# A change to a kernel

A Trainium2 kernel in Tile for eight cores. Each change is traced through the code before it is run; then its result is given, and at the end why.

## The inputs

From the reference program:

~~~python
kernel_name = 'mk_recurrent_d1_jaxref_r8_b64d6f'
~~~

The reference program's inputs, by name, type and shape, before any split over the cores:

~~~text
L0_attn_hidden_states: bfloat16 [4, 512, 256]
L0_attn_W_qkv: bfloat16 [256, 8192]
L0_attn_W_z: bfloat16 [256, 4096]
L0_attn_W_b: bfloat16 [256, 32]
L0_attn_W_a: bfloat16 [256, 32]
L0_attn_conv_w: bfloat16 [8192, 4]
L0_attn_dt_bias: bfloat16 [32]
L0_attn_A_log: bfloat16 [32]
L0_attn_norm_w: bfloat16 [128]
L0_attn_W_out: bfloat16 [4096, 256]
L0_ffn_W_router: bfloat16 [8, 256]
L0_ffn_W_sgate: bfloat16 [1, 256]
L0_ffn_Ws_gate_up: bfloat16 [256, 1408]
L0_ffn_Ws_down: bfloat16 [704, 256]
L0_ffn_We_gate_up: bfloat16 [8, 256, 352]
L0_ffn_We_down: bfloat16 [8, 176, 256]
~~~

## The kernel

This version passes the check below.

~~~python
import ml_dtypes
import numpy as np
import concourse.bass as bass
import concourse.tile as tile
from concourse import mybir
BF = mybir.dt.bfloat16
F32 = mybir.dt.float32
ACT = mybir.ActivationFunctionType
ALU = mybir.AluOpType
AX = mybir.AxisListType
NEG = -30000.0
G_FLOOR = -100.0
def input_shard_spec():
    return {
        "L0_attn_hidden_states": (("core_a", "core_b"), None, None),
        "L0_attn_W_z": (None, "hbm"),
        "L0_attn_W_b": (None, "hbm"),
        "L0_attn_W_a": (None, "hbm"),
        "L0_attn_dt_bias": ("hbm",),
        "L0_attn_A_log": ("hbm",),
        "L0_attn_W_out": ("hbm", None),
    }
def _consts():
    bf = ml_dtypes.bfloat16
    ident = np.eye(128, dtype=np.float32)
    mask = np.where(np.arange(128)[None, :] >= np.arange(128)[:, None], 0.0, NEG)
    ones = np.ones((128, 128), np.float32)
    sel = np.zeros((128, 2, 16), np.float32)
    for r in range(96):
        sel[r, (r // 16) % 2, r % 16] = 1.0
    cb = np.concatenate(
        [ident, np.tile(mask, (1, 4)), ones / 128.0, sel.reshape(128, -1)], axis=1
    ).astype(bf)
    tri = (np.arange(128)[:, None] <= np.arange(128)[None, :]).astype(np.float32)
    cf = np.concatenate([tri, np.ones((128, 128), np.float32)], axis=1).astype(np.float32)
    return cb, cf
def kernel(tc: tile.TileContext, ins: dict, outs: list) -> None:
    nc = tc.nc
    ins = {k: v[tuple(slice(None) for _ in v.shape)] for k, v in ins.items()}
    x = ins["L0_attn_hidden_states"]
    Wqkv = ins["L0_attn_W_qkv"]
    Wz = ins["L0_attn_W_z"]
    out = outs[0][:, :, :]
    cb_np, cf_np = _consts()
    cb_d = nc.inline_tensor(cb_np, name="cbtab")
    cf_d = nc.inline_tensor(cf_np, name="cftab")
    pid = nc.partition_id()
    half = nc.snap(pid & 1) if hasattr(nc, "snap") else pid & 1
    V, S, G, T, Q = nc.vector, nc.scalar, nc.gpsimd, nc.tensor, nc.sync
    with (
        tc.sbuf_pool(name="per", bufs=1) as per,
        tc.sbuf_pool(name="rot", bufs=2) as rot,
        tc.psum_pool(name="bulk", bufs=3) as bkp,
        tc.psum_pool(name="inv", bufs=2) as ivp,
        tc.psum_pool(name="rec", bufs=3) as rcp,
    ):
        def ms(shape=(128, 512), dt=F32):
            return bkp.tile(list(shape), dt, name="bkps", tag="bkps")
        pjt = ms
        def iv(shape):
            return ivp.tile(list(shape), F32, name="ivps", tag="ivps")
        def rc(shape=(128, 4, 128)):
            return rcp.tile(list(shape), F32, name="rcps", tag="rcps")
        ro = rc
        def drain(gen):
            for _ in gen:
                pass
        def weave(*parts):
            live = list(parts)
            while live:
                for it in list(live):
                    for _ in range(it[1]):
                        if next(it[0], live) is live:
                            live.remove(it)
                            break
        xt = per.tile([128, 4, 256], BF, name="xt", tag="xt")
        Q.dma_start(out=xt[:], in_=x[0].rearrange("(c p) d -> p c d", p=128))
        cw_d = ins["L0_attn_conv_w"].flatten().rearrange("(t f) -> t f", f=512)
        cwr = per.tile([32, 512], BF, name="cwr")
        Q.dma_start(out=cwr[0:8, :], in_=cw_d[bass.ds(half * 8, 8), :])
        Q.dma_start(out=cwr[8:16, :], in_=cw_d[bass.ds(half * 8 + 16, 8), :])
        Q.dma_start(out=cwr[16:32, :], in_=cw_d[bass.ds(half * 16 + 32, 16), :])
        cb = per.tile([128, cb_np.shape[1]], BF, name="cb")
        S.dma_start(out=cb[:], in_=cb_d[:, :])
        cf = per.tile([128, 256], F32, name="cf")
        S.dma_start(out=cf[:], in_=cf_d[:, :])
        ident = cb[:, 0:128]
        mask4 = cb[:, 128:640]
        ones = cb[:, 640:768]
        def selg(h):
            return cb[0:96, 768 + h:769 + h].broadcast_to([96, 128])
        def seln(h):
            return cb[0:96, 784 + h:785 + h].broadcast_to([96, 128])
        tri = cf[:, 0:128]
        onesf = cf[:, 128:256]
        wab = per.tile([128, 2, 32], BF, name="wab")
        S.dma_start(out=wab[:, :, 0:16], in_=ins["L0_attn_W_a"].rearrange("(k p) h -> p k h", p=128))
        S.dma_start(out=wab[:, :, 16:32], in_=ins["L0_attn_W_b"].rearrange("(k p) h -> p k h", p=128))
        dtb = per.tile([128, 2, 16], BF, name="dtb")
        S.dma_start(out=dtb[:, 0, :], in_=ins["L0_attn_dt_bias"][None, :].broadcast_to([128, 16]))
        S.dma_start(out=dtb[:, 1, :], in_=ins["L0_attn_A_log"][None, :].broadcast_to([128, 16]))
        nw = per.tile([128, 1], BF, name="nw")
        S.dma_start(out=nw[:], in_=ins["L0_attn_norm_w"][:, None])
        Wqkv_r = Wqkv.rearrange("(k p) n -> p k n", p=128)
        Wz_r = Wz.rearrange("(k p) n -> p k n", p=128)
        def wload(src):
            a = rot.tile([128, 2, 512], BF, name="w", bufs=3)
            Q.dma_start(out=a[:], in_=src)
            return a
        def wqkv(base, n):
            return wload(Wqkv_r[:, :, bass.ds(half * n + base, 512)])
        mhalf = per.tile([128, 16], F32, name="mhalf")
        G.memset(mhalf[:], -0.5)
        zrow = per.tile([1, 128], BF, name="zrow")
        G.memset(zrow[:], 0.0)
        I32 = mybir.dt.int32
        def rsqrt(dst, src, n, nm):
            it = rot.tile([128, n], I32, name=f"rq_i{nm}")
            a = rot.tile([128, n], F32, name=f"rq_a{nm}")
            V.tensor_scalar(it[:], src.bitcast(I32), 1, None, op0=ALU.logical_shift_right)
            V.tensor_scalar(it[:], it[:], -1.0, 1597463007.0, op0=ALU.mult, op1=ALU.add)
            yv = it[:].bitcast(F32)
            for k in range(3):
                V.tensor_tensor(a[:], yv, yv, op=ALU.mult)
                V.scalar_tensor_tensor(a[:], a[:], -0.5, src, op0=ALU.mult, op1=ALU.mult)
                V.scalar_tensor_tensor(yv if k < 2 else dst, a[:], 1.5, yv, op0=ALU.add, op1=ALU.mult)
        warm = rot.tile([128, 512], BF, name="warm", tag="sq")
        G.memset(warm[:].bitcast(mybir.dt.uint32), 0)
        for i in range(3):
            p = ms()
            for j in range(4):
                T.matmul(p[:], warm[:, 0:128], warm[:], start=(j == 0), stop=(j == 3))
        def layernorm(src, n, nm):
            st = per.tile([128, n, 6], F32, name=f"st{nm}")
            mv = per.tile([128, n, 2], F32, name=f"mv{nm}")
            for c in range(n):
                V.bn_stats(out=st[:, c, :], in_=src[:, c, :])
                V.bn_aggr(out=mv[:, c, :], in_=st[:, c, :])
            rs = per.tile([128, n], F32, name=f"rs{nm}")
            V.tensor_scalar(rs[:], mv[:, :, 1], 1e-5, None, op0=ALU.add)
            rv = per.tile([128, n], F32, name=f"rv{nm}")
            G.tensor_tensor(rv[:], rs[:], mhalf[:, 0:n], op=ALU.pow)
            return mv, rv
        def transpose_to(dst_fn, src, n):
            for k in range(2):
                tp = ms((128, n * 128), BF)
                for c in range(n):
                    T.transpose(tp[:, c * 128:(c + 1) * 128], src[:, c, k * 128:(k + 1) * 128], ident)
                V.tensor_copy(dst_fn(k), tp[:])
        cwT = per.tile([128, 4, 32], BF, name="cwT")
        tp = ms((128, 4, 32), BF)
        for tap in range(4):
            T.transpose(tp[:, tap, :], cwr[:].rearrange("p (c t) -> p t c", t=4)[:, tap, :], ident[0:32, 0:32])
        V.tensor_copy(cwT[:], tp[:])
        mv, rs = layernorm(xt, 4, "a")
        xn = per.tile([128, 4, 256], BF, name="xn", tag="xn")
        for c in range(4):
            V.tensor_scalar(xn[:, c, :], xt[:, c, :], mv[:, c, 0:1], rs[:, c:c + 1], op0=ALU.subtract, op1=ALU.mult)
        xnT = per.tile([128, 2, 512], BF, name="xnT")
        transpose_to(lambda k: xnT[:, k, :], xn, 4)
        def project(w, t0, dve=(3,)):
            tiles = []
            for i in range(4):
                m = rot.tile([128, 515], BF, name="mx", bufs=5)
                dg = rot.tile([128, 4, 128], BF, name="dg", bufs=4)
                p = ms()
                for k in range(2):
                    T.matmul(p[:], w[:, k, i * 128:(i + 1) * 128], xnT[:, k, :], start=(k == 0), stop=(k == 1))
                G.affine_select(out=dg[:], in_=cwT[:, :, t0 + i:t0 + i + 1].broadcast_to([128, 4, 128]), pattern=[[0, 4], [-1, 128]],
                                compare_op=ALU.is_equal, fill=0.0, base=0, channel_multiplier=1)
                G.memset(m[:, 0:3], 0.0)
                if i not in dve:
                    S.activation(m[:, 3:515], p[:], ACT.Copy)
                else:
                    V.tensor_copy(m[:, 3:515], p[:])
                tiles.append((m, dg))
                yield m, dg
        def conv_channel(mdg, dst):
            m, dg = mdg
            o = ms()
            for tap in range(4):
                T.matmul(o[:], dg[:, tap, :], m[:, tap:tap + 512], start=(tap == 0), stop=(tap == 3))
            S.activation(dst, o[:], ACT.Silu)
        def conv_token(tiles, dst):
            for c in range(4):
                p = ms()
                for i in range(4):
                    m, dg = tiles[i]
                    for tap in range(4):
                        T.matmul(p[:, i * 128:(i + 1) * 128], m[:, c * 128 + tap:c * 128 + tap + 128], dg[:, tap, :], start=(tap == 0), stop=(tap == 3))
                S.activation(dst(c), p[:], ACT.Silu)
        K = []
        for g in range(2):
            K.append([rot.tile([128, 8, 512], BF, name="Dp"), rot.tile([128, 8, 384], BF, name="EB"), rot.tile([128, 32, 128], BF, name="N")])
        kraw = [rot.tile([128, 4, 512], BF, name="kraw", tag="kq") for g in range(2)]
        abps = ms((128, 4, 32))
        for c in range(4):
            for k in range(2):
                T.matmul(abps[:, c, :], xnT[:, k, c * 128:(c + 1) * 128], wab[:, k, :], start=(k == 0), stop=(k == 1))
        ab = per.tile([128, 4, 32], F32, name="ab")
        V.tensor_tensor(ab[:, :, 0:16], abps[:, :, 0:16], dtb[:, 0:1, :].broadcast_to([128, 4, 16]), op=ALU.add)
        V.tensor_scalar(ab[:, :, 16:32], abps[:, :, 16:32], -1.0, None, op0=ALU.mult)
        sp = per.tile([128, 4, 32], F32, name="sp")
        S.activation(sp[:], ab[:], ACT.Softplus)
        eA = per.tile([128, 16], F32, name="eA")
        S.activation(eA[:], dtb[:, 1, :], ACT.Exp)
        for i, mdg in enumerate(project(wqkv(2048, 1024), 8, dve=(0, 1, 2, 3))):
            conv_channel(mdg, kraw[0][:, i, :])
        gt = per.tile([128, 4, 16], F32, name="gt")
        V.tensor_tensor(gt[:], sp[:, :, 0:16], eA[:, None, :].broadcast_to([128, 4, 16]), op=ALU.mult)
        V.tensor_scalar(gt[:], gt[:], -1.0, G_FLOOR, op0=ALU.mult, op1=ALU.max)
        gps = ms((128, 2, 64))
        gt2 = gt[:].rearrange("p c h -> p (c h)")
        T.matmul(gps[:, 0, :], tri, gt2, start=True, stop=True)
        T.matmul(gps[:, 1, :], onesf, gt2, start=True, stop=True)
        GG = per.tile([128, 2, 4, 16], F32, name="GG")
        V.tensor_copy(GG[:, 0].rearrange("p c h -> p (c h)"), gps[:, 0, :])
        eGn = per.tile([128, 4, 16], BF, name="eGn")
        eGC = per.tile([128, 4, 16], F32, name="eGC")
        V.tensor_copy(eGC[:].rearrange("p c h -> p (c h)"), gps[:, 1, :])
        V.tensor_tensor(GG[:, 1], sp[:, :, 16:32], GG[:, 0], op=ALU.add)
        V.tensor_scalar(GG[:, 1], GG[:, 1], -1.0, None, op0=ALU.mult)
        G3 = per.tile([128, 4, 3, 2, 16], BF, name="G3")
        GGv = GG[:].rearrange("p k c h -> p c k h")
        res = per.tile([128, 4, 2, 16], F32, name="res")
        V.tensor_copy(G3[:, :, 0], GGv)
        V.tensor_tensor(res[:], GGv, G3[:, :, 0], op=ALU.subtract)
        V.tensor_copy(G3[:, :, 1], res[:])
        V.tensor_tensor(res[:], res[:], G3[:, :, 1], op=ALU.subtract)
        V.tensor_copy(G3[:, :, 2], res[:])
        T96 = per.tile([96, 512], BF, name="T96")
        tp = ms((96, 512), BF)
        for c in range(4):
            T.transpose(tp[:, c * 128:(c + 1) * 128], G3[:, c].rearrange("p s k h -> p (s k h)"), ident)
        V.tensor_copy(T96[:], tp[:])
        dcol = per.tile([128, 16, 4], BF, name="dcol")
        marks = {}
        def decay(g, Dp, EB):
            for hl in range(8):
                h = 8 * g + hl
                d = pjt()
                T.matmul(d[:], selg(h), T96[:], start=True, stop=False)
                for c in range(4):
                    T.matmul(d[:, c * 128:(c + 1) * 128], T96[:, c * 128:(c + 1) * 128], seln(h), start=False, stop=False, skip_group_check=True)
                T.matmul(d[:], ident, mask4, start=False, stop=True)
                S.activation(Dp[:, hl, :], d[:], ACT.Exp)
                e = pjt((128, 384))
                T.matmul(e[:], selg(h), T96[:, 128:512], start=True, stop=True)
                S.activation(EB[:, hl, :], e[:], ACT.Exp)
                yield
            V.tensor_copy(dcol[:, 8 * g:8 * g + 8, :], Dp[:].rearrange("p h (c t) -> p h c t", c=4)[:, :, :, 127])
        kT = [per.tile([128, 4, 512], BF, name=f"kT{g}") for g in range(2)]
        ktok = [per.tile([128, 4, 512], BF, name=f"ktok{g}") for g in range(2)]
        epsq = per.tile([128, 4, 8], F32, name="epsq")
        T64 = per.tile([128, 32, 64], BF, name="T64")
        G.memset(T64[0:64].rearrange("p u t -> p (u t)").bitcast(mybir.dt.uint32), 0)
        def sumsq(srcT, E):
            sp_ = ms((128, 4, 4))
            for h in range(4):
                sq = rot.tile([128, 512], BF, name="sq")
                if E is V:
                    V.tensor_tensor(sq[:], srcT[:, h, :], srcT[:, h, :], op=ALU.mult)
                else:
                    S.activation(sq[:], srcT[:, h, :], ACT.Square)
                for c in range(4):
                    T.matmul(sp_[:, c, h:h + 1], sq[:, c * 128:(c + 1) * 128], ones[:, 0:1], start=True, stop=True)
            return sp_
        def keys(gs):
            n = len(gs)
            kr = rot.tile([128, n, 4, 4], F32, name="kr")
            rk = rot.tile([128, n, 16], F32, name="rk")
            for i, g in enumerate(gs):
                V.tensor_scalar(kr[:, i], sumsq(kraw[g], V)[:], 128.0, 1e-6, op0=ALU.mult, op1=ALU.add)
            rsqrt(rk[:].rearrange("p g c -> p (g c)"), kr[:].rearrange("p g c h -> p (g c h)"), 16 * n, "k")
            for i, g in enumerate(gs):
                E = S if g else V
                for h in range(4):
                    tp = ms((128, 512), BF)
                    for c in range(4):
                        T.transpose(tp[:, c * 128:(c + 1) * 128], kraw[g][:, h, c * 128:(c + 1) * 128], ident)
                    for c in range(4):
                        o_, i_, r_ = ktok[g][:, c, h * 128:(h + 1) * 128], tp[:, c * 128:(c + 1) * 128], rk[:, i, c * 4 + h:c * 4 + h + 1]
                        if c < 2 and g:
                            S.activation(o_, i_, ACT.Copy, scale=r_)
                        else:
                            V.tensor_scalar(o_, i_, r_, None, op0=ALU.mult)
            for g in gs:
                for h in range(4):
                    tp = ms((128, 512), BF)
                    for c in range(4):
                        T.transpose(tp[:, c * 128:(c + 1) * 128], ktok[g][:, c, h * 128:(h + 1) * 128], ident)
                    if g:
                        S.activation(kT[g][:, h, :], tp[:], ACT.Copy)
                    else:
                        V.tensor_copy(kT[g][:, h, :], tp[:])
            for g in gs:
                Dp, N = K[g][0], K[g][2]
                for c in range(4):
                    p = ms((128, 4, 1, 128))
                    for kh in range(4):
                        kk = kT[g][:, kh, c * 128:(c + 1) * 128]
                        T.matmul(p[:, kh, 0, :], kk, kk, start=True, stop=True)
                    ks = rot.tile([128, 4, 1, 128], BF, name="ks")
                    if g:
                        S.activation(ks[:], p[:], ACT.Copy, scale=-1.0)
                    else:
                        V.tensor_scalar(ks[:], p[:], -1.0, None, op0=ALU.mult)
                    Nv = N[:].rearrange("p (k v c) t -> p c k v t", c=4, v=2)
                    Dv = Dp[:].rearrange("p (k v) (c t) -> p c k v t", c=4, v=2)
                    marks["k", g] = V.tensor_tensor(Nv[:, c], ks[:].broadcast_to([128, 4, 2, 128]), Dv[:, c], op=ALU.mult)
        def phase_q(g, Dp, EB):
            qT = rot.tile([128, 4, 512], BF, name="qT", tag="kq")
            for i, mdg in enumerate(project(wqkv(g * 512, 1024), 4 * g)):
                conv_channel(mdg, qT[:, i, :])
            qss = sumsq(qT, S)
            V.tensor_scalar(epsq[:, :, 4 * g:4 * g + 4], qss[:], 128.0 * 1.28e-4, 1.28e-10, op0=ALU.mult, op1=ALU.add)
            for kh in range(4):
                V.tensor_tensor(EB[:, 2 * kh:2 * kh + 2, :], EB[:, 2 * kh:2 * kh + 2, :], qT[:, kh:kh + 1, 128:512].broadcast_to([128, 2, 384]), op=ALU.mult)
            Dv = Dp[:].rearrange("p (k v) (c t) -> p c k v t", c=4, v=2)
            for c in range(4):
                p = ms((128, 4, 1, 128))
                for kh in range(4):
                    T.matmul(p[:, kh, 0, :], kT[g][:, kh, c * 128:(c + 1) * 128], qT[:, kh, c * 128:(c + 1) * 128], start=True, stop=True)
                ks = rot.tile([128, 4, 1, 128], BF, name="ks")
                S.activation(ks[:], p[:], ACT.Copy)
                G.tensor_tensor(Dv[:, c, 0:1], ks[:, 0:1].broadcast_to([128, 1, 2, 128]), Dv[:, c, 0:1], op=ALU.mult)
                V.tensor_tensor(Dv[:, c, 1:4], ks[:, 1:4].broadcast_to([128, 3, 2, 128]), Dv[:, c, 1:4], op=ALU.mult)
        def phase_v(g):
            vt = [rot.tile([128, 1024], BF, name="vtok", bufs=8) for _ in range(4)]
            gz = rot.tile([128, 8, 512], BF, name="gz")
            for n in range(2):
                tiles = list(project(wqkv(4096 + n * 512 + g * 1024, 2048), 16 + 8 * g + 4 * n))
                conv_token(tiles, lambda c: vt[c][:, n * 512:n * 512 + 512])
            for h in range(8):
                if h % 4 == 0:
                    w = wload(Wz_r[:, :, (8 * g + h) * 128:(8 * g + h) * 128 + 512])
                p = ms()
                for k in range(2):
                    T.matmul(p[:], w[:, k, (h % 4) * 128:(h % 4) * 128 + 128], xnT[:, k, :], start=(k == 0), stop=(k == 1))
                S.activation(gz[:, h, :], p[:], ACT.Silu)
            return vt, gz
        def invert(Ns):
            def big(dt=BF):
                return rot.tile([128, 2, 32, 32], dt, name="big4", tag="big4", bufs=5) if dt == BF else \
                    rot.tile([128, 2, 2, 16, 16], dt, name="big4", tag="big4", bufs=5)
            L = big()
            for g in range(2):
                for q in range(4):
                    s = slice(32 * q, 32 * q + 32)
                    V.transpose(out=L[s, g], in_=Ns[g][s, :, s].rearrange("p u t -> p t u"))
            T16 = big(F32)
            T16f = T16[:].rearrange("p g b t c -> p (g b) t c")
            NLb = rot.tile([128, 2, 2, 16, 16], BF, name="NLb", bufs=1)
            NLf = NLb[:].rearrange("p g b t c -> p (g b) t c")
            for b in range(2):
                V.tensor_copy(NLb[:, :, b], L[:, :, 16 * b:16 * b + 16, 16 * b:16 * b + 16])
            V.tensor_copy(T16[:], NLb[:])
            V.memset(T16[:].rearrange("p g b t c -> p (g b) (t c)")[:, :, 0::17], 1.0)
            pr_ = rot.tile([128, 4, 64], F32, name="prd", bufs=1)
            X = rot.tile([128, 2, 16, 16], F32, name="X", bufs=1)
            px = rot.tile([128, 2, 16, 16], F32, name="px", bufs=1)
            XR = ((V, 5, 16), (G, 0, 5))
            for E, r0, r1 in XR:
                E.tensor_copy(X[:, :, r0:r1], L[:, :, 16 + r0:16 + r1, 0:16])
            for m in range(0, 16):
                if 0 < m < 15:
                    r = 15 - m
                    pv = pr_[:, :, 0:r * m].rearrange("p b (i c) -> p b i c", c=m)
                    V.tensor_tensor(pv, NLf[:, :, m + 1:16, m:m + 1].broadcast_to([128, 4, r, m]),
                                    T16f[:, :, m:m + 1, 0:m].broadcast_to([128, 4, r, m]), op=ALU.mult)
                    V.tensor_tensor(T16f[:, :, m + 1:16, 0:m], T16f[:, :, m + 1:16, 0:m], pv, op=ALU.add)
                if m > 0:
                    for E, r0, r1 in XR:
                        n = r1 - r0
                        E.tensor_tensor(px[:, :, r0:r1, 0:m], L[:, :, 16 + r0:16 + r1, m:m + 1].broadcast_to([128, 2, n, m]),
                                        T16[:, :, 0, m:m + 1, 0:m].broadcast_to([128, 2, n, m]), op=ALU.mult)
                        E.tensor_tensor(X[:, :, r0:r1, 0:m], X[:, :, r0:r1, 0:m], px[:, :, r0:r1, 0:m], op=ALU.add)
            for m in range(0, 15):
                r = 15 - m
                for E, c0, c1 in XR:
                    n = c1 - c0
                    E.tensor_tensor(px[:, :, 0:r, c0:c1], NLb[:, :, 1, m + 1:16, m:m + 1].broadcast_to([128, 2, r, n]),
                                    X[:, :, m:m + 1, c0:c1].broadcast_to([128, 2, r, n]), op=ALU.mult)
                    E.tensor_tensor(X[:, :, m + 1:16, c0:c1], X[:, :, m + 1:16, c0:c1], px[:, :, 0:r, c0:c1], op=ALU.add)
            for b in range(2):
                V.tensor_copy(L[:, :, 16 * b:16 * b + 16, 16 * b:16 * b + 16], T16[:, :, b])
            V.tensor_copy(L[:, :, 16:32, 0:16], X[:])
            Tcs, TTcs = big(), big()
            for g in range(2):
                N, Tc, TTc = Ns[g], Tcs[:, g], TTcs[:, g]
                V.transpose(out=TTc.rearrange("p u t -> p t u"), in_=L[:, g])
                V.transpose(out=Tc.rearrange("p u c -> p c u"), in_=L[:, g].rearrange("p t c -> p c t"))
                Y = rot.tile([128, 32, 32], BF, name="Y", bufs=1)
                for ub in range(2):
                    us = slice(16 * ub, 16 * ub + 16)
                    y0, y1 = iv((128, 16, 32)), iv((128, 16, 32))
                    for i in range(16):
                        u = 16 * ub + i
                        T.matmul(y0[32:64, i, :], N[0:32, u, 32:64], Tc[0:32, u, :], start=True, stop=True)
                    for i in range(16):
                        u = 16 * ub + i
                        T.matmul(y1[96:128, i, :], N[64:96, u, 96:128], Tc[64:96, u, :], start=True, stop=True)
                    S.activation(Y[32:64, us, :], y0[32:64], ACT.Copy)
                    V.tensor_copy(Y[96:128, us, :], y1[96:128])
                    z0, z1, zz = iv((128, 16, 32)), iv((128, 16, 32)), iv((128, 16, 32))
                    for i in range(16):
                        u = 16 * ub + i
                        T.matmul(z0[0:32, i, :], Y[32:64, u, :], TTc[32:64, u, :], start=True, stop=True)
                    for i in range(16):
                        u = 16 * ub + i
                        T.matmul(z1[64:96, i, :], Y[96:128, u, :], TTc[96:128, u, :], start=True, stop=True)
                    for i in range(16):
                        u = 16 * ub + i
                        T.matmul(zz[32:64, i, :], TTc[32:64, u, :], Y[32:64, u, :], start=True, stop=True)
                    if ub == 0:
                        for q in range(4):
                            sl = slice(32 * q, 32 * q + 32)
                            if q % 2:
                                G.tensor_copy(N[sl, :, sl], TTc[sl])
                            else:
                                S.activation(N[sl, :, sl], TTc[sl], ACT.Copy)
                        G.tensor_copy(T64[0:32, :, 0:32], Tc[0:32])
                        G.tensor_copy(T64[32:64, :, 32:64], Tc[32:64])
                    S.activation(N[0:32, us, 32:64], z0[0:32], ACT.Copy)
                    S.activation(N[64:96, us, 96:128], z1[64:96], ACT.Copy)
                    V.tensor_copy(T64[32:64, us, 0:32], zz[32:64])
                for ub in range(4):
                    us = slice(8 * ub, 8 * ub + 8)
                    y = iv((128, 8, 64))
                    for i in range(8):
                        u = 8 * ub + i
                        T.matmul(y[64:128, i, :], N[0:64, u, 64:128], T64[0:64, u, :], start=True, stop=True)
                    S.activation(T64[64:128, us, :], y[64:128], ACT.Copy)
                    z = iv((128, 8, 64))
                    for i in range(8):
                        u = 8 * ub + i
                        T.matmul(z[0:64, i, :], T64[64:128, u, :], N[64:128, u, 64:128], start=True, stop=True)
                    V.tensor_copy(N[0:64, us, 64:128], z[0:64])
        spart = per.tile([128, 4, 256], BF, name="spart", tag="xn")
        def recur(K, Vs):
            Sprev = [None] * 4
            quads = [(g, b) for g in range(2) for b in range(2)]
            def psum(g, shape=(128, 4, 128)):
                return rc(shape) if g == 0 else iv(shape)
            def scaled(dst, c, col):
                for g in range(2):
                    G.tensor_tensor(dst[:, 8 * g:8 * g + 8, :].rearrange("p (k v) d -> p k v d", v=2),
                                    ktok[g][:, c].rearrange("p (k o d) -> p k o d", k=4, o=1).broadcast_to([128, 4, 2, 128]),
                                    col[:, 8 * g:8 * g + 8].rearrange("p (k v o) -> p k v o", v=2, o=1).broadcast_to([128, 4, 2, 128]), op=ALU.mult)
            def wide():
                return rot.tile([128, 16, 128], BF, name="big4", tag="big4", bufs=5)
            def prep(c):
                kd = kt = None
                if c < 3:
                    kd = wide()
                    scaled(kd, c, dcol[:, :, c])
                if c > 0:
                    ke = wide()
                    scaled(ke, c, eGn[:, c, :])
                    kt = wide()
                    for g, b in quads:
                        p = psum(g)
                        for h in range(4):
                            T.matmul(p[:, h, :], ke[:, 8 * g + 4 * b + h, :], K[g][2][:, (4 * b + h) * 4 + c, :], start=True, stop=True)
                        S.activation(kt[:, 8 * g + 4 * b:8 * g + 4 * b + 4, :], p[:], ACT.Copy)
                return kd, kt
            def finish(c, vps, ogs):
                ogc = rot.tile([128, 16, 128], BF, name="ogc", bufs=1)
                frs = []
                for g in range(2):
                    vs = rot.tile([128, 8], F32, name="vs")
                    V.tensor_tensor(vs[:].rearrange("p (k v) -> p k v", v=2), vps[g][:].rearrange("p (k v) -> p k v", v=2),
                                    epsq[:, c, 4 * g:4 * g + 4, None].broadcast_to([128, 4, 2]), op=ALU.add)
                    fr = rot.tile([128, 8], BF, name="fr")
                    G.tensor_tensor(fr[:], vs[:], mhalf[:, 0:8], op=ALU.pow)
                    frs.append(fr)
                yield
                for n, (g, b) in enumerate(quads):
                    fb = psum(g)
                    for h in range(4):
                        T.matmul(fb[:, h, :], frs[g][:, 4 * b + h:4 * b + h + 1].broadcast_to([128, 128]), ident, start=True, stop=True)
                    V.tensor_tensor(ogc[:, 4 * n:4 * n + 4, :], ogs[n][:], fb[:], op=ALU.mult)
                yield
                sps = rc((128, 256))
                for h in range(16):
                    T.matmul(sps[:], ogc[:, h, :], wo[:, h, :], start=(h == 0), stop=(h == 15))
                S.activation(spart[:, c, :], sps[:], ACT.Copy)
                yield
            pend = None
            nxt = prep(0)
            for c in range(4):
                cs = slice(c * 128, (c + 1) * 128)
                kd, kt = nxt
                Wt = []
                for n, (g, b) in enumerate(quads):
                    w = psum(g)
                    for h in range(4):
                        hh = 4 * b + h
                        T.matmul(w[:, h, :], K[g][2][:, hh * 4 + c, :], Vs[g][0][c][:, hh * 128:(hh + 1) * 128], start=True, stop=(c == 0))
                        if c > 0:
                            T.matmul(w[:, h, :], kt[:, 8 * g + hh, :], Sprev[n][:, h, :], start=False, stop=True)
                    W = rot.tile([128, 4, 128], BF, name="W", bufs=5)
                    S.activation(W[:], w[:], ACT.Copy)
                    Wt.append(W)
                old = list(Sprev)
                if c < 3:
                    for n, (g, b) in enumerate(quads):
                        s = psum(g)
                        for h in range(4):
                            T.matmul(s[:, h, :], kd[:, 8 * g + 4 * b + h, :], Wt[n][:, h, :], start=True, stop=True)
                        Sn = rot.tile([128, 4, 128], BF, name=f"S{n}")
                        if c == 0:
                            S.activation(Sn[:], s[:], ACT.Copy)
                        else:
                            for h in range(4):
                                hh = 8 * g + 4 * b + h
                                V.scalar_tensor_tensor(Sn[:, h, :], Sprev[n][:, h, :], eGC[:, c, hh:hh + 1], s[:, h, :], op0=ALU.mult, op1=ALU.add)
                        Sprev[n] = Sn
                if pend is not None:
                    next(pend)
                    next(pend)
                if c < 3:
                    nxt = prep(c + 1)
                if pend is not None:
                    next(pend)
                ogs, vps = [], []
                for g in range(2):
                    o2s = []
                    for b in range(2):
                        n, h0 = 2 * g + b, 4 * b
                        o = psum(g)
                        for h in range(4):
                            if c > 0:
                                T.matmul(o[:, h, :], old[n][:, h, :], K[g][1][:, h0 + h, (c - 1) * 128:c * 128], start=True, stop=False)
                            T.matmul(o[:, h, :], Wt[n][:, h, :], K[g][0][:, h0 + h, cs], start=(c == 0), stop=True)
                        o2 = rot.tile([128, 512], BF, name="o2", bufs=2)
                        S.activation(o2[:], o[:].rearrange("p h t -> p (h t)"), ACT.Square)
                        og_ = rot.tile([128, 4, 128], BF, name="og_", bufs=5)
                        V.tensor_tensor(og_[:], o[:], Vs[g][1][:, h0:h0 + 4, cs], op=ALU.mult)
                        o2s.append(o2)
                        ogs.append(og_)
                    vp_ = psum(g, (128, 8))
                    for h in range(8):
                        T.matmul(vp_[:, h:h + 1], o2s[h // 4][:, (h % 4) * 128:(h % 4 + 1) * 128], ones[:, 0:1], start=True, stop=True)
                    vps.append(vp_)
                pend = finish(c, vps, ogs)
            for _ in pend:
                pass
        def router():
            mvf, rsf = layernorm(xf_in, 2, "f")
            xf32 = per.tile([128, 2, 256], F32, name="xf32", tag="xt")
            for c in range(2):
                V.tensor_scalar(xf32[:, c, :], xf_in[:, c, :], mvf[:, c, 0:1], rsf[:, c:c + 1], op0=ALU.subtract, op1=ALU.mult)
            xfh = per.tile([128, 2, 256], BF, name="xfh", tag="xfh")
            V.tensor_copy(xfh[:], xf32[:])
            xfl = per.tile([128, 2, 256], BF, name="xfl")
            V.tensor_tensor(xfl[:], xf32[:], xfh[:], op=ALU.subtract)
            xfT = per.tile([128, 2, 256], BF, name="xfT")
            transpose_to(lambda k: xfT[:, k, :], xfh, 2)
            xflT = per.tile([128, 2, 256], BF, name="xflT")
            transpose_to(lambda k: xflT[:, k, :], xfl, 2)
            rtT = per.tile([128, 2, 9], BF, name="rtT")
            tp = ms((128, 2, 16), BF)
            for k in range(2):
                T.transpose(tp[:, k, 0:9], rt[:, k * 128:(k + 1) * 128], ident[0:9, 0:9])
            V.tensor_copy(rtT[:], tp[:, :, 0:9])
            lg = ms((128, 2, 16))
            for c in range(2):
                n = 0
                for src in (xfT, xflT):
                    for k in range(2):
                        T.matmul(lg[:, c, 0:9], src[:, k, c * 128:(c + 1) * 128], rtT[:, k, :], start=(n == 0), stop=(n == 3))
                        n += 1
            lgs = per.tile([128, 2, 9], F32, name="lgs")
            V.tensor_copy(lgs[:], lg[:, :, 0:9])
            top8 = per.tile([128, 2, 8], F32, name="top8")
            pr = per.tile([128, 2, 8], F32, name="pr")
            cmb = per.tile([128, 2, 9], F32, name="cmb")
            rsum = per.tile([128, 2], F32, name="rsum")
            for c in range(2):
                V.max(out=top8[:, c, :], in_=lgs[:, c, 0:8])
                V.tensor_scalar(pr[:, c, :], lgs[:, c, 0:8], top8[:, c, 0:1], None, op0=ALU.subtract)
            S.activation(pr[:], pr[:], ACT.Exp)
            S.activation(cmb[:, :, 8], lgs[:, :, 8], ACT.Tanh, scale=0.5)
            V.tensor_scalar(cmb[:, :, 8], cmb[:, :, 8], 0.5, 0.5, op0=ALU.mult, op1=ALU.add)
            V.tensor_reduce(out=rsum[:], in_=pr[:], axis=AX.X, op=ALU.add)
            V.reciprocal(rsum[:], rsum[:])
            for c in range(2):
                V.scalar_tensor_tensor(cmb[:, c, 0:8], lgs[:, c, 0:8], top8[:, c, 1:2], pr[:, c, :], op0=ALU.is_ge, op1=ALU.mult)
                V.tensor_scalar(cmb[:, c, 0:8], cmb[:, c, 0:8], rsum[:, c:c + 1], None, op0=ALU.mult)
            cmbh = per.tile([128, 2, 9], BF, name="cmbh")
            V.tensor_copy(cmbh[:], cmb[:])
            return xfT, cmbh
        def ffn(res):
            xfT, cmbh = route
            cmbB = rot.tile([128, 9, 2, 128], BF, name="cmbB", tag="kq")
            for e0, n in ((0, 2), (2, 2), (4, 2), (6, 2), (8, 1)):
                p = pjt((128, 2, 2, 128))
                for e in range(n):
                    for c in range(2):
                        T.matmul(p[:, e, c, :], cmbh[:, c, e0 + e:e0 + e + 1].broadcast_to([128, 128]), ident, start=True, stop=True)
                S.activation(cmbB[:, e0:e0 + n], p[:, 0:n], ACT.Copy)
            wgu_s = ins["L0_ffn_Ws_gate_up"].rearrange("(k p) (u n) -> p k u n", p=128, u=2)
            wgu_e = ins["L0_ffn_We_gate_up"].rearrange("e (k p) (u n) -> e p k u n", p=128, u=2)
            facc = rc((128, 2, 256))
            T.matmul(facc[:].rearrange("p c d -> p (c d)"), zrow[:], mask4[0:1, :], start=True, stop=False, skip_group_check=True)
            res.append(facc)
            yield
            for e in range(12):
                wg = rot.tile([128, 2, 2, 176], BF, name="wg", tag="w", bufs=3)
                wd = rot.tile([88, 2, 256], BF, name="wd", tag="sq")
                if e < 4:
                    for k in range(2):
                        Q.dma_start(out=wg[:, k], in_=wgu_s[:, k, :, e * 176:(e + 1) * 176])
                    dn = ins["L0_ffn_Ws_down"][e * 176:(e + 1) * 176, :]
                    col = 8
                else:
                    Q.dma_start(out=wg[:], in_=wgu_e[e - 4])
                    dn = ins["L0_ffn_We_down"][e - 4]
                    col = e - 4
                Q.dma_start(out=wd[:], in_=dn.rearrange("(i p) n -> p i n", p=88))
                pg, pu = pjt((88, 2, 256)), pjt((88, 2, 256))
                for u, p in ((0, pg), (1, pu)):
                    for i in range(2):
                        for k in range(2):
                            T.matmul(p[:, i, :], wg[:, k, u, i * 88:i * 88 + 88], xfT[:, k, :], start=(k == 0), stop=(k == 1))
                sg = rot.tile([88, 2, 256], BF, name="sg", tag="ks")
                S.activation(sg[:], pg[:], ACT.Silu)
                V.tensor_tensor(sg[:], sg[:], cmbB[0:88, col:col + 1].rearrange("p o c t -> p o (c t)").broadcast_to([88, 2, 256]), op=ALU.mult)
                hid = sg
                V.tensor_tensor(hid[:], pu[:], sg[:], op=ALU.mult)
                for c in range(2):
                    for i in range(2):
                        T.matmul(facc[:, c, :], hid[:, i, c * 128:(c + 1) * 128], wd[:, i, :], start=False, stop=(e == 11 and i == 1), skip_group_check=True)
                yield
        drain(decay(0, *K[0][0:2]))
        drain(decay(1, *K[1][0:2]))
        eGf = per.tile([128, 4, 16], F32, name="eGf")
        S.activation(eGf[:], GG[:, 0], ACT.Exp)
        V.tensor_scalar(eGn[:], eGf[:], -1.0, None, op0=ALU.mult)
        S.activation(eGC[:], eGC[:], ACT.Exp)
        for i, mdg in enumerate(project(wqkv(2560, 1024), 12, dve=(0, 1, 2, 3))):
            conv_channel(mdg, kraw[1][:, i, :])
        keys([0])
        keys([1])
        xf_in = per.tile([128, 2, 256], BF, name="xf_in")
        Q.dma_start(out=xf_in[:], in_=x[0].rearrange("(i c p) d -> i p c d", p=128, c=2)[bass.ds(half, 1)].rearrange("i p c d -> p (i c) d"))
        rt = per.tile([9, 256], BF, name="rt")
        Q.dma_start(out=rt[0:8, :], in_=ins["L0_ffn_W_router"][:, :])
        Q.dma_start(out=rt[8:9, :], in_=ins["L0_ffn_W_sgate"][:, :])
        wo = per.tile([128, 16, 256], BF, name="wo")
        Q.dma_start(out=wo[:], in_=ins["L0_attn_W_out"].rearrange("(h p) n -> p h n", p=128))
        invert([K[0][2], K[1][2]])
        Vs = [phase_v(g) for g in range(2)]
        for g in range(2):
            phase_q(g, *K[g][0:2])
        with tc.issue_after(marks["k", 1].ins):
            V.tensor_scalar(wo[:], wo[:], nw[:, 0:1], None, op0=ALU.mult)
            route = router()
        fres = []
        drain(ffn(fres))
        facc = fres[0]
        recur(K, Vs)
        gate = per.tile([128, 512], F32, name="gate", tag="xt")
        S.activation(gate[:], facc[:].rearrange("p c d -> p (c d)"), ACT.Silu)
        es = [rot.tile([128, 8, 512], BF, name="es0", tag="N"), rot.tile([128, 8, 512], BF, name="es1", tag="Dp")]
        ey = [rot.tile([128, 8, 256], BF, name=f"ey{i}", tag="kq") for i in range(2)]
        y = per.tile([128, 2, 256], BF, name="y", tag="xfh")
        with tc.collective(replica_groups=[list(range(8))], shared_outs=[es[0][:], es[1][:], ey[0][:], ey[1][:]], sems=3) as cc:
            for i in range(2):
                cc.remote_dma_broadcast_einops(es[i][:], spart[:, 2 * i:2 * i + 2, :].rearrange("p c d -> p (c d)"), remote_sem=cc.sems[0], repeat="R p f -> S p R f")
            cc.wait_inc(cc.sems[0], 32, acquire=[es[0][:], es[1][:]])
            st = rot.tile([128, 512], F32, name="stot", tag="w", bufs=3)
            vp = V.partition_id()
            vb = V.snap(vp & 6)
            stp = rot.tile([128, 2, 512], F32, name="stp", tag="big4", bufs=5)
            for i in range(2):
                V.tensor_tensor(stp[:, i], es[i][:, bass.ds(vb, 1), :].rearrange("p o f -> p (o f)"),
                                es[i][:, bass.ds(vb + 1, 1), :].rearrange("p o f -> p (o f)"), op=ALU.add)
            V.tensor_copy(st[:], stp[:, bass.ds(V.snap(vp & 1), 1), :].rearrange("p o f -> p (o f)"))
            V.tensor_tensor(st[:], st[:], gate[:], op=ALU.mult)
            V.tensor_tensor(y[:].rearrange("p c d -> p (c d)"), st[:], xf_in[:].rearrange("p c d -> p (c d)"), op=ALU.add)
            for i in range(2):
                cc.remote_dma_broadcast_einops(ey[i][:], y[:, i, :], remote_sem=cc.sems[1 + i], repeat="R p f -> S p R f")
            for i in range(2):
                cc.wait_inc(cc.sems[1 + i], 16, acquire=[ey[i][:]])
        for i in range(2):
            Q.dma_start(out=out.rearrange("b (i c p) d -> c p (b i) d", i=2, c=2)[i], in_=ey[i][:])
~~~

## The check

Each version is built for the chip and then run in the instruction-level simulator with its race detector on. The run must end, and the outputs must be finite and agree with the reference within bounds. A version can fail by a data race, a semaphore race, a deadlock, NaN or inf, wrong values, a read of memory that it has not written, or a refusal by the build. The simulator fills memory that was never written with NaN and refuses most reads of bytes that still belong to an earlier tile. Tile gives a tile its slot at its first write; tiles of one tag take their slots in the order in which the code first writes them, while other ready work may be reordered; a deadlock over slots is found when the kernel is built.

## Change 1, to the kernel above

~~~diff
--- before.py
+++ after.py
@@ -57,8 +57,8 @@
         def ms(shape=(128, 512), dt=F32):
             return bkp.tile(list(shape), dt, name="bkps", tag="bkps")
         pjt = ms
-        def iv(shape):
-            return ivp.tile(list(shape), F32, name="ivps", tag="ivps")
+        def iv(shape, dt=F32):
+            return ivp.tile(list(shape), dt, name="ivps", tag="ivps")
         def rc(shape=(128, 4, 128)):
             return rcp.tile(list(shape), F32, name="rcps", tag="rcps")
         ro = rc
@@ -115,8 +115,8 @@
         G.memset(zrow[:], 0.0)
         I32 = mybir.dt.int32
         def rsqrt(dst, src, n, nm):
-            it = rot.tile([128, n], I32, name=f"rq_i{nm}")
-            a = rot.tile([128, n], F32, name=f"rq_a{nm}")
+            it = rot.tile([128, n], I32, name=f"rq_i{nm}", bufs=1)
+            a = rot.tile([128, n], F32, name=f"rq_a{nm}", bufs=1)
             V.tensor_scalar(it[:], src.bitcast(I32), 1, None, op0=ALU.logical_shift_right)
             V.tensor_scalar(it[:], it[:], -1.0, 1597463007.0, op0=ALU.mult, op1=ALU.add)
             yv = it[:].bitcast(F32)
@@ -158,7 +158,7 @@
             V.tensor_scalar(xn[:, c, :], xt[:, c, :], mv[:, c, 0:1], rs[:, c:c + 1], op0=ALU.subtract, op1=ALU.mult)
         xnT = per.tile([128, 2, 512], BF, name="xnT")
         transpose_to(lambda k: xnT[:, k, :], xn, 4)
-        def project(w, t0, dve=(3,)):
+        def project(w, t0, dve=()):
             tiles = []
             for i in range(4):
                 m = rot.tile([128, 515], BF, name="mx", bufs=5)
@@ -193,7 +193,7 @@
         for g in range(2):
             K.append([rot.tile([128, 8, 512], BF, name="Dp"), rot.tile([128, 8, 384], BF, name="EB"), rot.tile([128, 32, 128], BF, name="N")])
         kraw = [rot.tile([128, 4, 512], BF, name="kraw", tag="kq") for g in range(2)]
-        abps = ms((128, 4, 32))
+        abps = iv((128, 4, 32))
         for c in range(4):
             for k in range(2):
                 T.matmul(abps[:, c, :], xnT[:, k, c * 128:(c + 1) * 128], wab[:, k, :], start=(k == 0), stop=(k == 1))
@@ -204,12 +204,10 @@
         S.activation(sp[:], ab[:], ACT.Softplus)
         eA = per.tile([128, 16], F32, name="eA")
         S.activation(eA[:], dtb[:, 1, :], ACT.Exp)
-        for i, mdg in enumerate(project(wqkv(2048, 1024), 8, dve=(0, 1, 2, 3))):
-            conv_channel(mdg, kraw[0][:, i, :])
         gt = per.tile([128, 4, 16], F32, name="gt")
         V.tensor_tensor(gt[:], sp[:, :, 0:16], eA[:, None, :].broadcast_to([128, 4, 16]), op=ALU.mult)
         V.tensor_scalar(gt[:], gt[:], -1.0, G_FLOOR, op0=ALU.mult, op1=ALU.max)
-        gps = ms((128, 2, 64))
+        gps = iv((128, 2, 64))
         gt2 = gt[:].rearrange("p c h -> p (c h)")
         T.matmul(gps[:, 0, :], tri, gt2, start=True, stop=True)
         T.matmul(gps[:, 1, :], onesf, gt2, start=True, stop=True)
@@ -229,22 +227,24 @@
         V.tensor_tensor(res[:], res[:], G3[:, :, 1], op=ALU.subtract)
         V.tensor_copy(G3[:, :, 2], res[:])
         T96 = per.tile([96, 512], BF, name="T96")
-        tp = ms((96, 512), BF)
+        tp = iv((96, 512), BF)
         for c in range(4):
             T.transpose(tp[:, c * 128:(c + 1) * 128], G3[:, c].rearrange("p s k h -> p (s k h)"), ident)
         V.tensor_copy(T96[:], tp[:])
+        for i, mdg in enumerate(project(wqkv(2048, 1024), 8, dve=(0, 1, 2, 3))):
+            conv_channel(mdg, kraw[0][:, i, :])
         dcol = per.tile([128, 16, 4], BF, name="dcol")
         marks = {}
         def decay(g, Dp, EB):
             for hl in range(8):
                 h = 8 * g + hl
-                d = pjt()
+                d = rc((128, 512))
                 T.matmul(d[:], selg(h), T96[:], start=True, stop=False)
                 for c in range(4):
                     T.matmul(d[:, c * 128:(c + 1) * 128], T96[:, c * 128:(c + 1) * 128], seln(h), start=False, stop=False, skip_group_check=True)
                 T.matmul(d[:], ident, mask4, start=False, stop=True)
                 S.activation(Dp[:, hl, :], d[:], ACT.Exp)
-                e = pjt((128, 384))
+                e = rc((128, 384))
                 T.matmul(e[:], selg(h), T96[:, 128:512], start=True, stop=True)
                 S.activation(EB[:, hl, :], e[:], ACT.Exp)
                 yield
@@ -255,7 +255,7 @@
         T64 = per.tile([128, 32, 64], BF, name="T64")
         G.memset(T64[0:64].rearrange("p u t -> p (u t)").bitcast(mybir.dt.uint32), 0)
         def sumsq(srcT, E):
-            sp_ = ms((128, 4, 4))
+            sp_ = rc((128, 4, 4)) if E is V else ms((128, 4, 4))
             for h in range(4):
                 sq = rot.tile([128, 512], BF, name="sq")
                 if E is V:
@@ -267,13 +267,12 @@
             return sp_
         def keys(gs):
             n = len(gs)
-            kr = rot.tile([128, n, 4, 4], F32, name="kr")
-            rk = rot.tile([128, n, 16], F32, name="rk")
+            kr = rot.tile([128, n, 4, 4], F32, name="kr", bufs=1)
+            rk = rot.tile([128, n, 16], F32, name="rk", bufs=1)
             for i, g in enumerate(gs):
                 V.tensor_scalar(kr[:, i], sumsq(kraw[g], V)[:], 128.0, 1e-6, op0=ALU.mult, op1=ALU.add)
             rsqrt(rk[:].rearrange("p g c -> p (g c)"), kr[:].rearrange("p g c h -> p (g c h)"), 16 * n, "k")
             for i, g in enumerate(gs):
-                E = S if g else V
                 for h in range(4):
                     tp = ms((128, 512), BF)
                     for c in range(4):
@@ -553,11 +552,11 @@
                 V.tensor_scalar(xf32[:, c, :], xf_in[:, c, :], mvf[:, c, 0:1], rsf[:, c:c + 1], op0=ALU.subtract, op1=ALU.mult)
             xfh = per.tile([128, 2, 256], BF, name="xfh", tag="xfh")
             V.tensor_copy(xfh[:], xf32[:])
-            xfl = per.tile([128, 2, 256], BF, name="xfl")
+            xfl = rot.tile([128, 2, 256], BF, name="xfl", tag="sq")
             V.tensor_tensor(xfl[:], xf32[:], xfh[:], op=ALU.subtract)
             xfT = per.tile([128, 2, 256], BF, name="xfT")
             transpose_to(lambda k: xfT[:, k, :], xfh, 2)
-            xflT = per.tile([128, 2, 256], BF, name="xflT")
+            xflT = rot.tile([128, 2, 256], BF, name="xflT", tag="o2")
             transpose_to(lambda k: xflT[:, k, :], xfl, 2)
             rtT = per.tile([128, 2, 9], BF, name="rtT")
             tp = ms((128, 2, 16), BF)
@@ -641,8 +640,7 @@
         S.activation(eGC[:], eGC[:], ACT.Exp)
         for i, mdg in enumerate(project(wqkv(2560, 1024), 12, dve=(0, 1, 2, 3))):
             conv_channel(mdg, kraw[1][:, i, :])
-        keys([0])
-        keys([1])
+        keys([0, 1])
         xf_in = per.tile([128, 2, 256], BF, name="xf_in")
         Q.dma_start(out=xf_in[:], in_=x[0].rearrange("(i c p) d -> i p c d", p=128, c=2)[bass.ds(half, 1)].rearrange("i p c d -> p (i c) d"))
         rt = per.tile([9, 256], BF, name="rt")
~~~

### Trace

**Step 1. The hunks in order.**
1. `iv(shape, dt=F32)`: the "ivps" tag (2 banks) gains a dtype.
2. `rsqrt`: `it` and `a` become `bufs=1`.
3. `project`: the default becomes `dve=()`, so ACT does every copy into `mx` for phase_q and phase_v.
4. `abps`: moves from "bkps" to "ivps".
5. The `kraw[0]` projection leaves its place between `eA` and `gt`; `gps` goes to `iv`.
6. The T96 transposes go to `iv((96, 512), BF)`; the `kraw[0]` projection now stands after the T96 copy. `decay` takes `d` and `e` from "rcps".
7. `sumsq`: an "rcps" tile if `E is V`, else "bkps".
8. `keys`: `kr` and `rk` become `bufs=1`; the unused `E` goes.
9. `router`: `xfl` goes to rot tag "sq", `xflT` to rot tag "o2".
10. `keys([0])`, `keys([1])` become `keys([0, 1])`.

**Step 2. PSUM shapes and space.** The pools hold 3 + 2 + 3 = 8 banks, unchanged. `d` is 512 fp32 = 2048 bytes, exactly a bank; `e` is 1536; `sp_` is 64; `abps` 512; `gps` 512; the BF `tp` 1024. Every tile fits one bank. `rc((128, 512))` passes a tuple which `list(shape)` accepts. In `iv`, the call `iv((96, 512), BF)` matches the new signature, and `psum` in `recur` calls `iv(shape)` with one argument, so F32 holds there. The transpose output is BF as its input `G3` is BF; 128 columns per run, even and aligned at 256-byte steps, so each pair of 2-byte elements is a whole word.

**Step 3. The "ivps" slots early on.** Does `abps`, `gps`, `tp` on two slots lock? `abps` takes slot 0; its readers are the two V operations that fill `ab`. `gps` takes slot 1; its readers are the copies into `GG[:, 0]` and `eGC`. `tp` needs slot 0: `ab` comes before `sp`, `sp` before `gt`, `gt` before `gps`, `gps` before `G3`, so the release of `abps` depends on nothing behind `tp`. The next "ivps" tile is `y0` in `invert`, after `gps` is freed. The chain only runs forward.

**Step 4. Accumulation bits in those banks.** `abps` runs four groups in one bank: c=0 with k=0 start, k=1 stop, then c=1 starts. The Trainium skill's PSUM page says a starting matmul clears the bits of the whole bank but not the data. Group c=0 is finished when c=1 starts, so its 32 columns keep their sums; the same holds at c=3. `gps` has two single-matmul groups. In `decay`, `d` starts over all 512 columns, then adds four 128-column products and the mask without another start; no other tile shares its bank while it lives. Bits left by the former owner of a slot are cleared by each tile's first start.

**Step 5. "rcps" order.** Code order: d0, e0, d1, e1, ... e15, then `sp_` for g=0 and g=1, then `facc`, then `recur`. With three slots: d0 in 0, e0 in 1, d1 in 2, e1 waits for the Exp of d0. Each `d` and `e` is read only by its ACT Exp, whose destinations `Dp` and `EB` are the first tiles of their tags. The last: `sp_` for g=0 waits for a freed decay bank, is written by 16 one-column matmuls (4 by 4, all read entries filled), and is freed by the V operation into `kr[:, 0]`. `facc` holds one bank to `gate`, as its lines already had it; `recur` gets two. `qss` passes S, so it remains in "bkps". No earlier tile awaits a later one.

**Step 6. The moved projection.** Do any lines between `eA` and T96 read `kraw[0]`? They touch `sp`, `eA`, `gt`, `GG`, `G3`, `T96`, none of it. First reader is `sumsq(kraw[0], V)`, later. The "w" load (3 slots), `mx` (5) and `dg` (4) keep their order: 2048 first, 2560 second, then values. In `project`, i=0 takes m and dg and yields; `conv_channel` reads them before i=1; four tiles fit. The "kq" order is `kraw[0]`, `kraw[1]`, `qT`, `qT`, `cmbB`, then the two `ey`, and both kraw are written before `qT`.

**Step 7. `keys([0, 1])`.** n=2: `kr` is [128,2,4,4], `rk` is [128,2,16], and `rsqrt` is called with 16·2 = 32 columns; both rearranged views are [128,32]. Is the index right? `kr[:, i]` holds (c, h), flattened c·4+h; the reader is `rk[:, i, c * 4 + h:...]`. For g=1, h=3, c=3: column 16+15 = 31, the last. Right. `it` and `a` are allocated once now, so `bufs=1` never rotates; `yv` aliases `it`, and the last round writes `dst`. `marks["k", 1]` is set in the final loop for g=1, so the later `issue_after` finds it. The removed `E` has no remaining reader in `keys`; the branches test `g`.

**Step 8. `project` default.** With `()`, `i not in dve` is always true and `S.activation(m[:, 3:515], p[:], ACT.Copy)` runs; ACT may read PSUM, and writes BF in SBUF. `G.memset(m[:, 0:3], 0.0)` still fills the head. The two key calls pass all four indices explicitly.

**Step 9. `xfl` on "sq".** Slots are 1024 bytes: `sq` 512·2, `xfl` 2·256·2, `wd` 2·256·2. Code order: `warm`, 8 key squares, 8 query squares, `xfl`, 12 `wd`. Could `xfl` lie in a cycle with phase_q? `xfl` waits for the squares two back, which need `qT` and their `sp_` matmuls; these need ACT, TensorE and "bkps" banks that stand before the router's banks in code order. Nothing in phase_q reads a router output. `xfl` is freed by its four transposes; wd 0 may take the other slot and wd 1 follows `xfl`. The issue edge from `marks["k", 1]` points backward only.

**Step 10. `xflT` on "o2".** Default `bufs` of `rot` is 2, equal to the `bufs=2` of `o2`; both are 1024 bytes. `xflT` is fully written by two copies of [128,256] and read by the `lg` matmuls. `lg` feeds `cmbh`, then `ffn`, all before `recur`. `o2` number 0 takes the other slot; number 1 waits on `lg` alone. `xfT` stays in `per`, so the long-lived reads by `ffn` are safe. SBUF use falls by the two removed 1024-byte tiles, while neither borrowed tag grows.

**Step 11. Weighing.** No fault was found: the values are the same arithmetic, with tiles relocated and copies moved between engines. The riskiest new access is `xfl` in the "sq" ring between phase_q and the `wd` loads; it closes because `transpose_to(lambda k: xflT[:, k, :], xfl, 2)` is its only reader and stands ahead of every `wd`. A residual chance remains of a slot cycle through the scheduler's choices. The forecast is a pass.

Verdict before the run: it passes the check (chance of passing: 90 in 100).

### Result

The version passed the check.

## Why change 1 passed

A near version was refused by the build:

~~~text
ValueError: Not enough space for pool "rot" with 158.28125 kb per partition, max_allocated=0 in MemoryType.SB. There was 158.25 kb per partition left
Pool allocated at kernel.py:62
~~~

From that version to this one:

~~~diff
--- before.py
+++ after.py
@@ -116,6 +116,6 @@
         I32 = mybir.dt.int32
         def rsqrt(dst, src, n, nm):
-            it = rot.tile([128, n], I32, name=f"rq_i{nm}")
-            a = rot.tile([128, n], F32, name=f"rq_a{nm}")
+            it = rot.tile([128, n], I32, name=f"rq_i{nm}", bufs=1)
+            a = rot.tile([128, n], F32, name=f"rq_a{nm}", bufs=1)
             V.tensor_scalar(it[:], src.bitcast(I32), 1, None, op0=ALU.logical_shift_right)
             V.tensor_scalar(it[:], it[:], -1.0, 1597463007.0, op0=ALU.mult, op1=ALU.add)
@@ -268,6 +268,6 @@
         def keys(gs):
             n = len(gs)
-            kr = rot.tile([128, n, 4, 4], F32, name="kr")
-            rk = rot.tile([128, n, 16], F32, name="rk")
+            kr = rot.tile([128, n, 4, 4], F32, name="kr", bufs=1)
+            rk = rot.tile([128, n, 16], F32, name="rk", bufs=1)
             for i, g in enumerate(gs):
                 V.tensor_scalar(kr[:, i], sumsq(kraw[g], V)[:], 128.0, 1e-6, op0=ALU.mult, op1=ALU.add)
@@ -553,9 +553,9 @@
             xfh = per.tile([128, 2, 256], BF, name="xfh", tag="xfh")
             V.tensor_copy(xfh[:], xf32[:])
-            xfl = per.tile([128, 2, 256], BF, name="xfl")
+            xfl = rot.tile([128, 2, 256], BF, name="xfl", tag="sq")
             V.tensor_tensor(xfl[:], xf32[:], xfh[:], op=ALU.subtract)
             xfT = per.tile([128, 2, 256], BF, name="xfT")
             transpose_to(lambda k: xfT[:, k, :], xfh, 2)
-            xflT = per.tile([128, 2, 256], BF, name="xflT")
+            xflT = rot.tile([128, 2, 256], BF, name="xflT", tag="o2")
             transpose_to(lambda k: xflT[:, k, :], xfl, 2)
             rtT = per.tile([128, 2, 9], BF, name="rtT")
~~~

SBUF space is where this could most easily have broken. `keys([0, 1])` makes n=2, so `it`, `a` (n=32), `kr` and `rk` each grow from 64 to 128 bytes per partition. With the default two slots, that is 4 × 128 × 2 = 1024 bytes in "rot", against 4 × 64 × 2 = 512 in the first kernel.

The near version's message gives the balance: 158.28125 kb wanted, 158.25 left, short by 0.03125 kb, or 32 bytes. Its differing lines account for this. It kept two slots for all four tiles, and it kept `xfl` and `xflT`, 2 × 256 × 2 = 1024 bytes each, in "per", which leaves less for "rot".

Here `bufs=1` on the four tiles takes back 512 bytes, so "rot" wants 157.78125 kb. Moving the two router tiles to the equal-sized "sq" and "o2" slots frees 2048 bytes, leaving 160.25. The margin is about 2.47 kb. Any one of the three hunks would cover 32 bytes by this count (not run).

One slot costs no correctness: `keys` is now called once, so the four tiles have no second generation. `xfl` and `xflT` have their last readers in `router`, ahead of the `wd` and `o2` writes. The rule, from the message and the code: a pool must fit in what is left.

On a chip. No chip run of this version is shown, and a pass in the simulator leaves that open.

The trace in hindsight. Steps 7 and 10 came nearest the deciding point. Step 10's total holds on recount: "per" falls by 2048 bytes, and the four `keys` tiles take 4 × 128 = 512 bytes in "rot", as 4 × 64 × 2 = 512 before. The trace never set the n=2 doubling against the `bufs=1` lines, so it did not see why they are there or that 32 bytes decided the near version. It ranked `xfl` in the "sq" ring as the riskiest place instead. The pass settles the doubt of a slot cycle in the simulator's build. No step rested on left-out lines; step 11's residual chance of a cycle was a guess.

To carry over. When merging calls enlarges tiles in a nearly full SBUF pool, multiply each new size by its slot count and set the sum against the space left. Check too that a tile cut to one slot has no second generation on which its own release depends, and that a tile moved to another tag fits its slot, or that the larger slots fit in the space left, and that its release depends on no later tile that needs its slot.
